# A change to a kernel

A Trainium2 kernel in raw Bass. Each change is traced through the code before it is run; then its result is given, and at the end why.

## The inputs

From the reference program:

~~~python
kernel_name = 'mk_adaln_d2_jaxref_r8_111f4b'
~~~

The reference program's inputs, by name, type and shape:

~~~text
L0_attn_x: float32 [8, 512, 128]
L0_attn_w_qkv: float32 [128, 384]
L0_attn_b_qkv: float32 [384]
L0_attn_w_proj: float32 [128, 128]
L0_attn_b_proj: float32 [128]
L0_ffn_W1: float32 [8, 256, 128]
L0_ffn_b1: float32 [8, 256]
L0_ffn_W2: float32 [8, 128, 256]
L0_ffn_b2: float32 [8, 128]
L0_ffn_Wg: float32 [8, 128]
L0_ffn_bg: float32 [8]
L0_c: float32 [8, 128]
L0_wmod: float32 [128, 768]
L1_attn_Wq: float32 [128, 768]
L1_attn_Wk: float32 [128, 768]
L1_attn_Wv: float32 [128, 1536]
L1_attn_Wg: float32 [128, 1536]
L1_attn_Wo: float32 [1536, 128]
L1_attn_conv_q: float32 [768, 4]
L1_attn_conv_k: float32 [768, 4]
L1_attn_conv_v: float32 [1536, 4]
L1_attn_Wgk: float32 [128, 12]
L1_attn_Wb: float32 [128, 12]
L1_attn_b_b: float32 [12]
L1_attn_A_log: float32 [12]
L1_attn_dt_bias: float32 [12]
L1_attn_g_norm_weight: float32 [128]
L1_ffn_router_w: float32 [128, 8]
L1_ffn_w1: float32 [128, 512]
L1_ffn_b1: float32 [512]
L1_ffn_w2: float32 [512, 128]
L1_ffn_b2: float32 [128]
L1_c: float32 [8, 128]
L1_wmod: float32 [128, 768]
~~~

## The kernel

This version passes the check below. Parts that the changes do not touch are left out, as marked.

~~~python
from contextlib import ExitStack
import concourse.bass as bass
from concourse import mybir
F32 = mybir.dt.float32
BF16 = mybir.dt.bfloat16
U32 = mybir.dt.uint32
ALU = mybir.AluOpType
ACT = mybir.ActivationFunctionType
AX = mybir.AxisListType
P = 128
MASKED = -1.0e30
ENTER, LEAVE = (0, 3), 4
EXP_LN = "natural_log_exp_and_others"
IN_ROW = {
# ... lines 15 to 19 left out
    "top_d": 1, "top_e": 1, "comb_ready": 1, "ct_ps": 1, "ct_sb": 1, "b2_ps": 1, "hid_ps": 16, "hid_sb": 16,
    "moe_ps": 8, "moe_acc": 8, "gb_ps": 1, "gb_z": 1, "gb_e": 1, "gk_ready": 1, "z_ps": 24, "tap0": 24, "taps": 24, "taps_added": 24,
    "qkv_t": 24, "vt_ps": 12, "v_tok": 12, "gm_ready": 4, "small_ps": 1, "kt_ps": 8, "qt_ps": 8, "dec_ready": 1,
    "k_sq": 8, "q_sq": 8, "k_ss": 4, "q_ss": 4, "k_norm": 4, "q_norm": 4, "beta_ready": 4, "v_scaled": 4, "kd_ready": 4, "lower_ps": 16, "l_ps": 12,
    "dt_ready": 12, "g_ps": 12, "gd_ready": 12, "qk2_ps": 12, "pt_ready": 12,
# ... lines 25 to 31 stand in the diff
    return b * IN_ROW[signal.name] + ahead * IN_ROW[signal.name] + k
def wide(ap, shape):
    return ap.unsqueeze(len(ap.shape)).to_broadcast(shape)
def adaln_two_layers(nc, L0_attn_x, L0_attn_w_qkv, L0_attn_b_qkv, L0_attn_w_proj, L0_attn_b_proj, L0_ffn_W1, L0_ffn_b1,
                     L0_ffn_W2, L0_ffn_b2, L0_ffn_Wg, L0_ffn_bg, L0_c, L0_wmod, L1_attn_Wq, L1_attn_Wk, L1_attn_Wv,
# ... lines 37 to 40 left out
    NT = T // P
# ... lines 42 to 47 left out
    HD, DK, DV = 12, 64, 128
    NP = HD // 2
    NG, GH = 3, 4
    NL, LH = 2, 6
    L_16, L_SB, L_PS = 3 * NL, 5 * NL, 8 * NL
    HS = [slice(0, 8, 2), slice(1, 8, 2), slice(8, 12)]
# ... lines 54 to 57 left out
    NQK, NCV = 2 * NP, 2 * NP + HD
    FT = L1_ffn_w1.shape[1] // P
    BS = 16
    NBK = P // BS
    with ExitStack() as ctx:
# ... lines 63 to 66 left out
        banks = ctx.enter_context(nc.psum_tensor("bank", [P, 8 * 512], F32))
        PS = [banks[:, 512 * i:512 * (i + 1)] for i in range(8)]
# ... lines 69 to 77 left out
        mask_q = sb("mask_q", [P, GH, P], BF16)
        mask_k = sb("mask_k", [P, GH, P], BF16)
# ... lines 80 to 87 left out
        wgate = sb("wgate", [P, HD * DV])
        w1 = sb("w1", [P, FT * P])
        w2 = sb("w2", [P, FT, D])
# ... lines 91 to 93 left out
        conv = sb("conv", [P, NCV, 4])
# ... lines 95 to 102 left out
        b1f = sb("b1f", [P, FT])
# ... lines 104 to 119 left out
        vq = sb("vq", [P, NQK * T + NT * HD * DV])
# ... lines 121 to 145 left out
        rb, qse, dl, ob = heads(rb_a), heads(qse_a), heads(dl_a), heads(ob_a)
        osq, og = rb, heads(t_a)
# ... lines 148 to 152 left out
        state = sb("state", [P, NP, DV])
# ... lines 154 to 158 left out
        def gate(c):
            return ogt if c + 1 < NT else bm2
# ... lines 161 to 172 left out
        fac = sb("fac", [P, 3, HD])
# ... lines 174 to 192 left out
        hid1 = arena[:, 0:FT * T].rearrange("p (j t) -> p j t", j=FT)
# ... lines 194 to 221 left out
        dve_step, act_step = sig("dve_step"), sig("act_step")
# ... lines 223 to 246 left out
        ks_ps, r_ready, qs_ps, qse_ready, yd_ps, dl_ready, pd_ps, o_ready, su_ps, sd_ready, s_ready = [sig(n) for n in (
            "ks_ps", "r_ready", "qs_ps", "qse_ready", "yd_ps", "dl_ready", "pd_ps", "o_ready", "su_ps", "sd_ready", "s_ready")]
        gt_ps, gate_ready, osq_ready, ot_ready, of_ready, on_ready, og_ready, og_ps, ogt_ready, wo_ps, wo_done = [
            sig(n) for n in ("gt_ps", "gate_ready", "osq_ready", "ot_ready", "of_ready", "on_ready", "og_ready", "og_ps",
                             "ogt_ready", "wo_ps", "wo_done")]
        rt_ps, rt_d, rt_e, rt_ready, f_ps, f_sb, f2_ps = [sig(n) for n in (
            "rt_ps", "rt_d", "rt_e", "rt_ready", "f_ps", "f_sb", "f2_ps")]
        ln_bank = PS[0]
        qk_banks, v_bank = PS[0:2], PS[2]
        y2_bank, proj_bank = PS[4], PS[5]
        max_banks, y_bank, yt_bank = [PS[0], PS[7]], PS[5], PS[7]
        HALF = [(t, range(h, h + n)) for t, n in enumerate((8, 4, 2, 2)) for h in range(0, HG, n)]
        NU = len(HALF)
        UNITS = [(t, range(hs.start + HG * i, hs.stop + HG * i)) for i in range(2) for t, hs in HALF]
        def unit_banks(u):
            return [(1, 3), (3, 5)][u % 2] if u < NU else [(3, 5), (6, 8)][(u - NU) % 2]
        def unit_scores(u):
            t, hs = UNITS[u]
            a, z = unit_banks(u)
            per_bank = len(hs) // 2
            pair = banks[:, 512 * a:512 * z].rearrange("p (i w) -> p i w", i=2)
            return pair[:, :, 0:per_bank * (t + 1) * P].rearrange("p i (h w) -> p i h w", h=per_bank)
        def score_t_bank(h, i):
            return PS[(3, 4, 6)[i] if h >= HG and h % 2 == 0 else i]
        logit_bank, comb_bank, b2_bank = PS[1], PS[0], PS[1]
        rt_bank = PS[0]
        def hid_bank(n):
            return PS[2 + n % 4]
        def moe_bank(e):
            return PS[6 + e % 2]
        gb_bank = PS[1]
        def z_bank(n):
            return PS[2 + n % 3]
        def vt_bank(i):
            return PS[6 + i % 2]
        dec_bank, few_banks = PS[5], [PS[0], PS[1], PS[5]]
        def k_banks(c):
            return [PS[6:8], few_banks, PS[2:4], PS[2:4]][c]
        def q_banks(c):
            return PS[0:2] if c else PS[6:8]
        def l_banks(c):
            return few_banks if c < 2 else PS[2:5]
        def g_banks(c):
            return few_banks if c < 2 else PS[0:3]
        def qk2_banks(c):
            return few_banks if c < 2 else PS[3:6]
# ... lines 293 to 299 stand in the diff
            return PS[s % 2 * 4 + g]
        def f_bank(j):
            return PS[6 + j % 2]
        f2_bank = PS[5]
        Z_LEAD = 3
# ... lines 305 to 312 left out
        first = [(name, 0) for name in ("mask", "keys", "key_scale", "gram", "queries", "query_scale", "attend")]
        second = [(name, 1) for name in ("keys", "queries", "key_scale", "query_scale", "mask")]
        pe_stages = ([("conv", 0)] + first[1:4] + [("conv", 1)] + first[4:] + [("conv", 2)] + second
                     + [("conv", 3), ("values", 0), ("gram", 1), ("attend", 1), ("conv", 4)])
        pe_stages += [("levels", 0), ("values", 1), ("keys", 2), ("queries", 2), ("key_part", 0), ("mask", 2), ("unknowns", 0), ("query_part", 0),
                      ("outputs", 0), ("gate_first", 0), ("gram", 2), ("attend", 2), ("gate", 0)]
        pe_stages += [("levels", 1), ("keys", 3), ("queries", 3), ("key_part", 1), ("mask", 3), ("unknowns", 1), ("query_part", 1),
                      ("outputs", 1), ("turn_out", 0), ("gram", 3), ("project", 0), ("attend", 3), ("gate_first", 1), ("gate", 1)]
        pe_stages += [("levels", 2), ("key_part", 2), ("query_part", 2), ("unknowns", 2),
                      ("outputs", 2), ("turn_out", 1), ("gate_first", 2), ("project", 1), ("gate", 2)]
        pe_stages += [("levels", 3), ("enter_norm", 1), ("gate_first", 3), ("gate", 3), ("enter_qkv", 1),
                      ("key_part", 3), ("query_part", 3), ("unknowns", 3), ("outputs", 3),
                      ("turn_out", 2), ("project", 2), ("turn_out", 3), ("project", 3)]
        act_stages = [("conv", 0)] + first + [("conv", 1)] + second + [("conv", 2), ("conv", 3)]
        act_stages += [("levels", 0), ("values", 1), ("keys", 2), ("queries", 2), ("mask", 2),
                       ("unknowns", 0), ("key_scale", 2), ("query_scale", 2), ("query_part", 0)]
        act_stages += [("gate", 0), ("levels", 1), ("rms", 0), ("keys", 3), ("queries", 3), ("mask", 3),
                       ("unknowns", 1), ("key_scale", 3), ("query_scale", 3), ("query_part", 1), ("project", 0)]
        act_stages += [("gate", 1), ("rms", 1), ("levels", 2), ("query_part", 2), ("unknowns", 2), ("project", 1)]
        act_stages += [("gate", 2), ("levels", 3), ("enter_stats", 1), ("rms", 2), ("enter_norm", 1), ("enter_h", 1), ("gate", 3),
                       ("enter_q", 1), ("enter_k", 1), ("enter_qkv", 1), ("query_part", 3), ("unknowns", 3),
                       ("square", 3), ("project", 2), ("rms", 3), ("scale", 3), ("project", 3)]
        dve_stages = [("conv", 0)] + first + [("conv", 1)] + second[:2] + [("subst", 0)] + second[2:] + [("conv", 2), ("gram", 1), ("attend", 1)]
        dve_stages += [("levels", 0), ("subst", 1), ("keys", 2), ("differences", 0), ("queries", 2), ("key_scale", 2),
                       ("outputs", 0), ("gram", 2), ("attend", 2)]
        dve_stages += [("levels", 1), ("rms", 0), ("subst", 2), ("differences", 1), ("keys", 3), ("queries", 3), ("scale", 0), ("key_scale", 3),
# ... lines 339 to 350 stand in the diff
            (w1[:, :], L1_ffn_w1), (w2[:, :, :], L1_ffn_w2.rearrange("(j p) n -> p j n", p=P)),
            (wgb[:, 0:HD], L1_attn_Wgk), (wgb[:, HD:2 * HD], L1_attn_Wb),
            (router0[:, :], L0_ffn_Wg.rearrange("e d -> d e")), (router1[:, :], L1_ffn_router_w),
            (conv[:, 0:NP, :], L1_attn_conv_q.rearrange("(n p) k -> p n k", p=P)),
            (conv[:, NP:NQK, :], L1_attn_conv_k.rearrange("(n p) k -> p n k", p=P)),
            (conv[:, NQK:NCV, :], L1_attn_conv_v.rearrange("(n p) k -> p n k", p=P)),
# ... lines 357 to 388 left out
        def _(pe):
# ... lines 390 to 393 left out
            for i, (l, j) in enumerate([(l, j) for l in range(2) for j in (0, 1, 3, 4)]):
                mm(PS[0][:, i * NB:(i + 1) * NB], wmod[:, l, j, :], c_t[:, l, :], start=True, stop=True)
            for l in range(2):
                last = mm(PS[1][0:NB, l * 2 * D:(l + 1) * 2 * D].rearrange("b (j d) -> b j d", j=2), c_t[:, l, :],
                          wmod[:, l, 2::3, :], start=True, stop=True)
            last.then_inc(prologue_ps, 1)
            def keep_warm(bank, n):
                for _ in range(n):
                    mm(PS[bank][:, :], ident_bf[:, :], mask_k[:, :, :].rearrange("p h w -> p (h w)"), start=True, stop=True)
# ... lines 403 to 409 left out
            def enter_qkv(b, ahead):
                pe.wait_ge(h_ready, at(b, h_ready, ENTER[ahead] + 1))
                if ahead:
                    pe.wait_ge(gate_ready, at(b, gate_ready, NG * (NT - 1)))
# ... lines 414 to 418 left out
            def scores(b, ahead, u):
                t, hs = UNITS[u]
                if u == 0:
                    pe.wait_ge(stacks_in[0], at(b, stacks_in[0], 32, ahead))
                    pe.wait_ge(v_ready, at(b, v_ready, 1, ahead))
                elif u == NU:
                    pe.wait_ge(stacks_in[1], at(b, stacks_in[1], 32, ahead))
                    pe.wait_ge(s_max, at(b, s_max, NU - 1, ahead))
                elif u != 1 and u != NU + 1:
                    pe.wait_ge(s_max, at(b, s_max, u - 1, ahead))
                e = (t + 1) * P
                per_bank = len(hs) // 2
                for i in range(2):
                    ps = PS[unit_banks(u)[0] + i][:, 0:per_bank * e].rearrange("p (h w) -> p h w", h=per_bank)
                    for j in range(per_bank):
                        h = hs[per_bank * i + j]
                        mm(ps[:, j, :], q_stack[:, h, t * P:e], k_stack[:, h, 0:e], start=(j == 0), stop=False)
                    last = mm(ps[:, :, t * P:e], ident_bf[:, :], mask_q[:, 0:per_bank, :], start=False, stop=True)
                last.then_inc(s_ps, 1)
            enter_norm(0, 0)
            enter_qkv(0, 0)
            pe.wait_ge(consts_in, CONSTS)
            pe.wait_ge(v_ready, 1)
            for i in range(2 * NW):
# ... lines 443 to 446 left out
                last = tr(PS[2 + n % 6][:, i % 4 * P:(i % 4 + 1) * P], raw[:, i % NW, :], ident[:, :])
                if i % 4 == 3:
                    last.then_inc(prologue_ps, 1)
            pe.wait_ge(weights_turned, 2 * NW // 4)
            for u in range(NU):
                scores(0, 0, u)
# ... lines 453 to 459 stand in the diff
                    pe.wait_ge(h_ready, at(b, h_ready, k + 1))
                def lower():
                    lowers[0] += 1
                    return at(b, lower_ps, lowers[0])
                def move_maxima(i):
                    pe.wait_ge(m_parts, at(b, m_parts, i + 1))
                    tr(max_banks[i][0:MR, 0:P // 2].bitcast(BF16), mparts[:, i, :, :].rearrange("p n m -> p (n m)"), ident_bf[:, :]).then_inc(m_ps, 1)
                def scores_t(h):
                    if h % HG == 0:
                        pe.wait_ge(m_in[h // HG], at(b, m_in[h // HG], 16))
                    for i, lot in enumerate(([0], [1], [2, 3])):
# ... lines 471 to 473 left out
                        elif h == HG:
                            pe.wait_ge(s_max, at(b, s_max, 2 * NU))
# ... lines 476 to 509 left out
                scores(b, 0, NU)
                scores(b, 0, NU + 1)
                move_maxima(0)
                keep_warm(5, 10)
                for u in range(NU + 2, NU + 6):
                    scores(b, 0, u)
                scores_t(0)
                scores(b, 0, NU + 6)
                scores_t(1)
                scores(b, 0, NU + 7)
                scores_t(2)
                scores(b, 0, NU + 8)
                scores(b, 0, NU + 9)
                scores_t(3)
                scores(b, 0, NU + 10)
# ... lines 525 to 607 left out
                def decays():
                    pe.wait_ge(gk_ready, at(b, gk_ready, 1))
                    steps_of = gk[:, :, :].rearrange("p c h -> p (c h)")
                    for k, mask in enumerate((upto, later, ones)):
                        last = mm(dec_bank[:, k * NT * HD:(k + 1) * NT * HD], mask[:, :], steps_of, start=True, stop=True)
                    last.then_inc(small_ps, 1)
                pe.wait_ge(wc_in, at(b, wc_in, 48))
                def convolve(i):
# ... lines 616 to 643 left out
                def keys(c):
# ... lines 645 to 648 left out
                    elif c > 2:
                        pe.wait_ge(gate_ready, at(b, gate_ready, NG * (c - 2)))
# ... lines 651 to 656 left out
                def mask(c):
# ... lines 658 to 685 left out
                def gram(c):
                    if c == 0:
                        n = pe_stops[0] + Z_LEAD
                        pe.wait_ge(taps, at(b, taps, n - 2))
                        keep_warm(2 + n % 3, 20)
                    if c < 2:
                        pe.wait_ge(dt_ready, at(b, dt_ready, NG * (c + 1)))
                    else:
                        pe.wait_ge(o_ready, at(b, o_ready, NG * (c - 1)))
# ... lines 695 to 700 left out
                def levels(c):
# ... lines 702 to 710 left out
                    else:
                        pe.wait_ge(o_ready, at(b, o_ready, NG * c))
                        pe.wait_ge(wo_done, at(b, wo_done, c - 1))
                    for s in range(8):
                        keep_warm(3, {3: 4, 4: 2, 6: 2}.get(s, 0))
                        for g in range(NL):
# ... lines 717 to 729 left out
                            for j in range(LH):
# ... lines 731 to 738 left out
                                for q in (0, DK) if s != 4 else (0,):
                                    r = slice(q, q + DK)
                                    up, low = slice(q, q + 32), slice(q + 32, q + DK)
# ... lines 742 to 755 left out
                def gate_first(c):
                    if c == 0:
                        pe.wait_ge(s_ready, at(b, s_ready, 3))
                    elif c == 2:
                        pe.wait_ge(o_ready, at(b, o_ready, NG * (c + 1)))
                    elif c + 1 == NT:
                        pe.wait_ge(wo_done, at(b, wo_done, c - 1))
                    gate_group(c, 0)
                def gate_proj(c):
# ... lines 765 to 768 left out
                    elif c + 1 < NT:
# ... lines 770 to 772 left out
                        pe.wait_ge(wo_done, at(b, wo_done, c))
                        gate_group(c, 2)
                    else:
                        pe.wait_ge(gate_ready, at(b, gate_ready, NG * c))
# ... lines 777 to 780 left out
                def state_products(c, first, done, banks):
                    sl = slice(c * P, (c + 1) * P)
# ... lines 783 to 791 left out
                def key_part(c):
# ... lines 793 to 798 left out
                    else:
                        pe.wait_ge(gate_ready, at(b, gate_ready, NG * (c if c + 1 < NT else NT)))
# ... lines 801 to 820 left out
                def outputs(c):
                    if c + 1 < NT:
                        pe.wait_ge(kd_ready, at(b, kd_ready, c + 1))
                        for i, lot in enumerate((range(0, 4), range(4, NP))):
                            pe.wait_ge(dl_ready, at(b, dl_ready, NG * c + (2 if i == 0 else 3)))
                            ps = su_banks[i]
                            for n in lot:
                                for s in range(2):
                                    last = mm(ps[DK * s:DK * (s + 1), n % 4 * DV:(n % 4 + 1) * DV], kd[:, c % 2, 2 * n + s, :],
# ... lines 830 to 833 left out
                    for g in range(NG):
                        if c + 1 == NT:
                            pe.wait_ge(dl_ready, at(b, dl_ready, NG * c + g + 1))
                        pe.wait_ge(qse_ready, at(b, qse_ready, NG * c + g + 1))
                        ps = low_banks[g]
                        for j, h in enumerate(range(HD)[HS[g]]):
# ... lines 840 to 847 stand in the diff
                        if c + 1 == NT:
                            pe.wait_ge(on_ready, at(b, on_ready, g + 1))
                        if g == 0 and c + 2 < NT:
                            pe.wait_ge(s_ready, at(b, s_ready, 2 * c + 5))
                        ps = og_banks[g]
                        for j in range(GH):
# ... lines 854 to 862 stand in the diff
                        last = mm(ps[:, 0:D], ogt[:, h, :], wo[:, h, :], start=(h == 0), stop=(h == HD - 1))
                    last.then_inc(wo_ps, 1)
                walk = {"conv": convolve, "values": values, "keys": keys, "queries": queries, "mask": mask, "gram": gram, "attend": attend,
                        "levels": levels, "project": project,
                        "gate_first": gate_first, "gate": gate_proj, "turn_out": turn_out, "key_part": key_part, "query_part": query_part,
                        "unknowns": unknowns, "outputs": outputs,
                        "enter_norm": lambda ahead: enter_norm(b, ahead), "enter_qkv": lambda ahead: enter_qkv(b, ahead)}
# ... lines 870 to 877 stand in the diff
                    last = mm(ps[:, t * NE:(t + 1) * NE], h_t[:, t * P:(t + 1) * P], router1[:, :], start=True, stop=True)
                last.then_inc(rt_ps, 1)
                for j in range(FT):
# ... lines 881 to 895 stand in the diff
        def _(dve):
            V = nc.vector
            pro = [0]
            def then(ins):
                pro[0] += 1
# ... lines 901 to 910 left out
            ps4 = PS[0][:, 0:8 * NB].rearrange("p (n k b) -> p n k b", k=2, b=NB)
# ... lines 912 to 914 left out
            then(V.tensor_copy(g_tmp, PS[1][0:NB, :]))
# ... lines 916 to 920 left out
            def turn_weights():
                for n in range(2 * NW // 4):
                    dve.wait_ge(prologue_ps, n + 2)
                    dst = w1t if n < NW // 4 else w2t
                    V.tensor_copy(dst[:, n % (NW // 4) * 4:n % (NW // 4) * 4 + 4, :],
                                  PS[2 + n % 6][:, :].rearrange("p (n m) -> p n m", m=P)).then_inc(weights_turned, 1)
# ... lines 927 to 964 left out
            def enter_qkv(b, ahead):
# ... lines 966 to 968 left out
            def row_max(b, ahead, u):
                t, hs = UNITS[u]
                dve.wait_ge(s_ps, at(b, s_ps, u + 1, ahead))
                dst = mx[:, hs.start:hs.stop, t].rearrange("p (i h) -> p i h", i=2)
                V.reduce_max(dst, unit_scores(u), AX.X).then_inc(s_max, 1)
            def split_maxima(b, ahead, i):
                m = mx[:, HG * i:HG * (i + 1), :].rearrange("p h c -> p (h c)")
                dve.wait_ge(s_max, at(b, s_max, NU * (i + 1), ahead))
# ... lines 977 to 988 left out
            enter_qkv(0, 0)
            turn_weights()
            for u in range(NU):
                row_max(0, 0, u)
            split_maxima(0, 0, 0)
            with dve.Fori(0, NB) as b:
# ... lines 995 to 1005 left out
                for u in range(NU, 2 * NU):
                    row_max(b, 0, u)
                split_maxima(b, 0, 1)
                for g in range(4):
# ... lines 1010 to 1013 left out
                    V.tensor_tensor(y_tok[:, :, 32 * g:32 * (g + 1)].rearrange("p c (h d) -> p c h d", d=DA), ps[:, :, :, 0:DA],
                                    wide(rec[:, :, :], [P, NT, 4, DA]), ALU.mult).then_inc(y_norm, 1)
# ... lines 1016 to 1094 left out
                def convolve(i):
                    for n in lots(tap_stops)[i]:
                        dve.wait_ge(tap0, at(b, tap0, n + 1))
                        ps, a = z_bank(n), acc[:, n % 4, :]
                        for k in (2, 3):
                            ins = V.scalar_tensor_tensor(a[:, k:T], ps[:, 0:T - k], conv[:, n, 3 - k:4 - k], a[:, k:T], ALU.mult, ALU.add)
# ... lines 1101 to 1118 left out
                def gram(c):
                    for g, hs in enumerate(HS):
# ... lines 1121 to 1128 left out
                        V.tensor_tensor(bms[c % 2][:, hs, :], g_banks(c)[g][:, :].rearrange("p (h t) -> p h t", h=GH), dt[:, hs, :], ALU.mult).then_inc(gd_ready, 1)
                def attend(c):
                    for g, hs in enumerate(HS):
                        dve.wait_ge(qk2_ps, at(b, qk2_ps, NG * c + g + 1))
                        V.tensor_tensor(pt[:, c % 2, hs, :], qk2_banks(c)[g][:, :].rearrange("p (h t) -> p h t", h=GH), dt[:, hs, :], ALU.mult).then_inc(pt_ready, 1)
# ... lines 1134 to 1148 left out
                def levels(c):
                    dve.wait_ge(t_in, at(b, t_in, 16 * 16 * (c + 1)))
                    for s in range(3):
                        for g in range(NL):
                            hs = slice(LH * g, LH * (g + 1))
                            dve.wait_ge(lv_ps, at(b, lv_ps, L_PS * c + NL * s + g + 1))
                            ps = level_bank(s, g)[:, 0:LH * DK].rearrange("p (h t) -> p h t", h=LH)
                            if s == 0:
                                if c == 0 and g == 0:
                                    dve.wait_ge(z_ps, at(b, z_ps, NCV))
                                ins = V.tensor_tensor(ub[:, hs, :], ps, mask16d[:, :].unsqueeze(1).to_broadcast([P, LH, DK]), ALU.mult)
                            elif s == 1:
# ... lines 1161 to 1164 left out
                                V.tensor_tensor(xw[0:DK, hs, 0:DK], x16[0:DK, hs, :], ps[0:DK], ALU.subtract)
                                ins = V.tensor_tensor(xw[DK:P, hs, DK:P], x16[DK:P, hs, :], ps[DK:P], ALU.subtract)
                            else:
                                ins = V.tensor_tensor(tw[:, hs, :], t16[:, hs, :], ps, ALU.subtract)
                            ins.then_inc(lv_16, 1)
                def differences(c):
# ... lines 1171 to 1177 left out
                def outputs(c):
                    if c + 1 < NT:
                        dve.wait_ge(sd_ready, at(b, sd_ready, c + 1))
                        for i in range(2):
# ... lines 1182 to 1184 left out
                            ns = slice(4 * i, min(4 * i + 4, NP))
                            n = ns.stop - ns.start
                            V.tensor_tensor(state[:, ns, :], su_banks[i][:, 0:n * DV].rearrange("p (n v) -> p n v", n=n), sdec[:, ns, :], ALU.add).then_inc(s_ready, 1)
                    for g, hs in enumerate(HS):
                        dve.wait_ge(pd_ps, at(b, pd_ps, NG * c + g + 1))
                        dve.wait_ge(qse_ready, at(b, qse_ready, NG * c + g + 1))
                        if c and g == 0:
                            dve.wait_ge(og_ready, at(b, og_ready, c))
                        V.tensor_tensor(ob[:, hs, :], low_banks[g][:, :].rearrange("p (h t) -> p h t", h=GH), qse[:, hs, :], ALU.add).then_inc(o_ready, 1)
                def rms(c):
                    dve.wait_ge(osq_ready, at(b, osq_ready, c + 1))
                    V.reduce_sum(fac[:, 0, :], osq, AX.X).then_inc(dve_step, 1)
                    dve.wait_ge(dve_step, step())
                    query_factor(c)
                def query_factor(c):
                    dve.wait_ge(q_norm, at(b, q_norm, c + 1))
                    V.tensor_scalar(fac[:, 1, :], rn[:, c, 0:HD], DK ** -0.5, None, ALU.mult).then_inc(dve_step, 1)
                    dve.wait_ge(dve_step, step())
                    V.tensor_tensor(fac[:, 2, :], fac[:, 1, :], fac[:, 1, :], ALU.mult).then_inc(dve_step, 1)
                    dve.wait_ge(dve_step, step())
                    V.tensor_tensor(fac[:, 0, :], fac[:, 0, :], fac[:, 2, :], ALU.mult).then_inc(ot_ready, 1)
                def square(c):
                    for g, hs in enumerate(HS):
                        dve.wait_ge(osq_ready, at(b, osq_ready, c + g + 1))
                        last = V.reduce_sum(fac[:, 0, hs], osq[:, hs, :], AX.X)
                    last.then_inc(dve_step, 1)
                    dve.wait_ge(dve_step, step())
                    query_factor(c)
                def scale(c):
# ... lines 1214 to 1233 stand in the diff
                    V.tensor_tensor(xs[:, c, :], xs[:, c, :], wide_x(c), ALU.add).then_inc(wo_done, 1)
                def wide_x(c):
                    return xn[:, c, :]
                walk = {"conv": convolve, "keys": keys, "queries": queries, "key_scale": key_scale, "gram": gram, "attend": attend, "subst": subst, "levels": levels, "differences": differences, "outputs": outputs, "rms": rms, "scale": scale,
                        "project": project}
                walk["square"] = square
                for stage in (enter_stats, enter_norm, enter_h, enter_qkv):
                    walk[stage.__name__] = lambda ahead, stage=stage: stage(b, ahead)
                for name, c in dve_stages:
                    if name in walk and (name, c) != ("rms", NT - 1):
                        walk[name](c)
                dve.wait_ge(wo_done, at(b, wo_done, NT))
                layer_norm(LEAVE, xs)
                top = small[:, 32:64].rearrange("p (c e) -> p c e", c=NT)
# ... lines 1248 to 1255 stand in the diff
                dve.wait_ge(dve_step, step())
                V.tensor_tensor(ex, logits, wide(tot, [P, NT, NE]), ALU.subtract).then_inc(rt_d, 1)
                dve.wait_ge(rt_e, at(b, rt_e, 1))
                V.reduce_sum(tot, ex, AX.X)
                for t in range(NT):
# ... lines 1261 to 1265 left out
                V.tensor_tensor(p2, top[:, :, 0:2], wide(r1, [P, NT, 2]), ALU.mult).then_inc(dve_step, 1)
# ... lines 1267 to 1271 left out
                V.tensor_tensor(p2, p2, wide(r1, [P, NT, 2]), ALU.mult).then_inc(dve_step, 1)
                dve.wait_ge(dve_step, step())
                V.tensor_tensor(tot, p2[:, :, 0], p2[:, :, 1], ALU.add).then_inc(rt_ready, 1)
                dve.wait_ge(rt_ready, at(b, rt_ready, 1))
                dve.wait_ge(b2_gated, at(b, b2_gated, 1))
                for t in range(NT):
# ... lines 1278 to 1284 stand in the diff
                    last = V.scalar_tensor_tensor(xn[:, t, :], f2_bank[:, t * D:(t + 1) * D], tot[:, t:t + 1], gates[:, 3, :], ALU.mult, ALU.mult)
# ... lines 1286 to 1292 stand in the diff
        def _(act):
            A = nc.scalar
            act.wait_ge(spare_made, 1)
            def flat(rows):
                return rows.rearrange("r h t -> (r h t)")
            n = (P - KS) * HA * T // P
# ... lines 1299 to 1309 left out
            def deviation(b, k):
                act.wait_ge(ln_var, at(b, ln_var, k + 1))
                A.activation(lnv[:, :], mv[:, 1, :], ACT.Ln, scale=1.0 / D, bias=eps5[:, 0:1]).then_inc(act_step, 1)
                act.wait_ge(act_step, step())
                A.activation(rstd[:, :], lnv[:, :], ACT.Exp, scale=-0.5).then_inc(ln_rstd, 1)
            def enter_stats(b, ahead):
                deviation(b, ENTER[ahead])
            def enter_qkv(b, ahead):
# ... lines 1318 to 1322 left out
            enter_qkv(0, 0)
# ... lines 1324 to 1328 left out
            with act.Fori(0, NB) as b:
# ... lines 1330 to 1340 left out
                for h in range(HA):
# ... lines 1342 to 1344 left out
                    for i, n in enumerate((T, T - P, T - 2 * P + P)):
                        act.wait_ge(st_ps, at(b, st_ps, 3 * h + i + 1))
                        A.activation(p_t[h // 4 % 2][:, h % 4, c0:c0 + n], score_t_bank(h, i)[:, 0:n], ACT.Exp, scale=SA).then_inc(p_ready, 1)
# ... lines 1348 to 1369 left out
                A.activation(zb, zb, ACT.Exp, scale=-1.0)
# ... lines 1371 to 1373 left out
                def first_tap(n):
# ... lines 1375 to 1377 left out
                    A.activation(acc[:, n % 4, :], z_bank(n)[:, :], ACT.Identity, scale=conv[:, n, 3:4])
                    A.activation(acc2[:, n % 3, 0:T - 1], z_bank(n)[:, 0:T - 1], ACT.Identity, scale=conv[:, n, 2:3]).then_inc(tap0, 1)
# ... lines 1380 to 1395 left out
                def convolve(i):
# ... lines 1397 to 1423 left out
                def key_scale(c):
# ... lines 1425 to 1427 left out
                    A.activation(rn[:, c, HD:2 * HD], ssq[:, c, HD:2 * HD], ACT.Exp, scale=0.5).then_inc(act_step, 1)
                    act.wait_ge(act_step, step())
                    A.activation(ssq[:, c, HD:2 * HD], ssq[:, c, HD:2 * HD], ACT.Exp, scale=-1.0).then_inc(k_norm, 1)
                def query_scale(c):
# ... lines 1432 to 1434 left out
                    A.activation(rn[:, c, 0:HD], ssq[:, c, 0:HD], ACT.Exp, scale=-0.5).then_inc(q_norm, 1)
                def mask(c):
                    for g in range(NG):
# ... lines 1438 to 1440 left out
                        A.activation(dt[:, GH * g:GH * (g + 1), :].rearrange("p h t -> p (h t)"), l_banks(c)[g][:, :], ACT.Exp).then_inc(dt_ready, 1)
                def levels(c):
                    lower = [(slice(32, 64), slice(0, 32)), (slice(96, P), slice(64, 96))]
                    for s in range(3, 8):
                        for g in range(NL):
                            hs = slice(LH * g, LH * (g + 1))
# ... lines 1447 to 1462 left out
                def gate_silu(c):
                    nc.scalar.preload_act_table_set("silu_and_others")
                    for g in range(NG):
                        act.wait_ge(gt_ps, at(b, gt_ps, NG * c + g + 1))
                        if c == 2 and g == 0:
                            act.wait_ge(wo_ps, at(b, wo_ps, c))
                        A.activation(gate(c)[:, GH * g:GH * (g + 1), :].rearrange("p h v -> p (h v)"), gate_banks(c)[g][:, :], ACT.Silu).then_inc(gate_ready, 1)
# ... lines 1470 to 1477 left out
                def unknowns(c):
                    for g in range(NG):
                        act.wait_ge(yd_ps, at(b, yd_ps, NG * c + g + 1))
                        A.copy(dl[:, HS[g], :], high_banks[g][:, :].rearrange("p (h v) -> p h v", h=GH)).then_inc(dl_ready, 1)
                def square(c):
                    for g, hs in enumerate(HS):
                        act.wait_ge(o_ready, at(b, o_ready, NG * c + g + 1))
                        A.activation(osq[:, hs, :], ob[:, hs, :], ACT.Square).then_inc(osq_ready, 1)
                def rms(c):
                    act.wait_ge(ot_ready, at(b, ot_ready, c + 1))
                    A.activation(fac[:, 0, :], fac[:, 0, :], ACT.Ln, scale=1.0 / DV, bias=eps5[:, 0:1]).then_inc(act_step, 1)
                    act.wait_ge(act_step, step())
                    A.activation(fac[:, 2, :], fac[:, 0, :], ACT.Exp, scale=-0.5).then_inc(of_ready, 1)
                def project(c):
                    act.wait_ge(o_ready, at(b, o_ready, NG * (c + 1)))
                    for g in range(NG):
                        act.wait_ge(og_ps, at(b, og_ps, NG * c + g + 1))
                        A.copy(ogt[:, GH * g:GH * (g + 1), :], og_banks[g][:, :].rearrange("p (h t) -> p h t", h=GH)).then_inc(ogt_ready, 1)
                walk = {"conv": convolve, "values": values, "keys": keys, "queries": queries, "key_scale": key_scale, "query_scale": query_scale,
                        "mask": mask, "levels": levels, "gate": gate_silu, "query_part": query_part, "unknowns": unknowns, "square": square, "rms": rms, "project": project,
                        "enter_stats": lambda ahead: enter_stats(b, ahead), "enter_qkv": lambda ahead: enter_qkv(b, ahead)}
                for name, c in act_stages:
                    if name in walk:
                        walk[name](c)
                layer_norm(LEAVE)
                act.wait_ge(rt_d, at(b, rt_d, 1))
                A.activation(small[:, 64:96], small[:, 64:96], ACT.Exp).then_inc(rt_e, 1)
                for j in range(FT):
# ... lines 1506 to 1511 left out
        def _(pool):
            G = nc.gpsimd
# ... lines 1514 to 1518 left out
            def keep(ap, pattern, base, step, fill, op=ALU.is_ge):
                return G.affine_select(out=ap, in_=ap, compare_op=op, fill=fill, base=base, pattern=pattern, channel_multiplier=step)
            m16 = mask16[:, :].rearrange("p (q k i) -> p q k i", q=4, k=2)
            G.memset(ident[:, :], 0.0)
            G.memset(ident_bf[:, :], 0.0)
            G.memset(ones[:, :], 1.0)
            G.memset(v_pad[:, 1:32 - DA], 0.0)
            G.memset(v_pad[:, 0:1], 1.0)
            G.memset(later[:, :], 1.0)
            G.memset(upto[:, :], 1.0)
            G.memset(mask_q[:, :, :], 0.0)
            G.memset(mask_k[:, :, :], 0.0)
            G.memset(m16[:, :, 0, :], 1.0)
            G.memset(m16[:, :, 1, :], 0.0)
            G.memset(eye16[:, :], 0.0)
            G.memset(eps5[:, :], 1e-5)
            then(G.memset(eps6[:, :], 1e-6))
            G.memset(eye16[:, 0:BS * BS:BS + 1], 1.0)
# ... lines 1537 to 1540 left out
            keep(mask_q[:, :, :], [[0, GH], [-1, P]], 0, 1, MASKED)
            keep(mask_k[:, :, :], [[0, GH], [1, P]], 0, -1, MASKED)
            then(keep(mask16[:, :].rearrange("p (q i) -> p q i", q=4), [[-32, 4], [0, 32]], -16, 1, 0.0))
            G.iota(iota8[:, :], pattern=[[1, NE]], base=0, channel_multiplier=0, allow_small_or_imprecise_dtypes=True)
            then(keep(mask16[:, :].rearrange("p (q i) -> p q i", q=4), [[32, 4], [0, 32]], 31, -1, 0.0))
            G.tensor_copy(mask16d[0:DK, :], mask16[0:DK, 0:DK])
            G.tensor_copy(mask16d[DK:P, :], mask16[DK:P, DK:P]).then_inc(masks_made, 1)
            def parts(b, ahead, i):
# ... lines 1549 to 1552 left out
                G.tensor_tensor(qkp[:, i, 0, :], f, one, ALU.mult).then_inc(qk_parts, 1)
                pool.wait_ge(qk_parts, at(b, qk_parts, PARTS * i + 1, ahead))
                G.tensor_tensor(rest[:, :], f, qkp[:, i, 0, :], ALU.subtract).then_inc(rest_made, 1)
                pool.wait_ge(rest_made, at(b, rest_made, 2 * i + 1, ahead))
                G.tensor_tensor(qkp[:, i, 1, :], rest[:, :], one, ALU.mult).then_inc(qk_parts, 1)
                pool.wait_ge(qk_parts, at(b, qk_parts, PARTS * i + 2, ahead))
                G.tensor_tensor(rest[:, :], rest[:, :], qkp[:, i, 1, :], ALU.subtract).then_inc(rest_made, 1)
                pool.wait_ge(rest_made, at(b, rest_made, 2 * i + 2, ahead))
                G.tensor_tensor(qkp[:, i, 2, :], rest[:, :], one, ALU.mult).then_inc(qk_parts, 1)
                pool.wait_ge(qk_parts, at(b, qk_parts, PARTS * i + 3, ahead))
            def enter_q(b, ahead):
                parts(b, ahead, 0)
            def enter_k(b, ahead):
                parts(b, ahead, 1)
            def enter_qkv(b, ahead):
# ... lines 1568 to 1572 left out
                G.tensor_tensor(v32[:, :, :, DA:32], pad, pad, ALU.mult).then_inc(v_pads, 1)
            enter_q(0, 0)
            enter_k(0, 0)
            enter_qkv(0, 0)
            pool.wait_ge(consts_in, CONSTS)
            with pool.Fori(0, NB) as b:
                pool.wait_ge(gates_in, at(b, gates_in, 16))
                G.tensor_tensor(gated[:, 1, :], b2f[:, :], gates[:, 3, :], ALU.mult).then_inc(b2_gated, 1)
                G.tensor_tensor(gated[:, 0, :], bproj[:, :], gates[:, 0, :], ALU.mult).then_inc(bp_gated, 1)
                pool.wait_ge(bp_gated, at(b, bp_gated, 1))
                pool.wait_ge(ln_xn, at(b, ln_xn, 1))
                G.tensor_tensor(xin[:, :, :], xin[:, :, :], gated[:, 0, :].unsqueeze(1).to_broadcast([P, NT, D]), ALU.add).then_inc(x_biased, 1)
                def convolve(i):
                    for n in lots(add_stops)[i]:
                        pool.wait_ge(taps, at(b, taps, n + 1))
                        G.tensor_tensor(acc[:, n % 4, 1:T], acc[:, n % 4, 1:T], acc2[:, n % 3, 0:T - 1], ALU.add).then_inc(taps_added, 1)
                def mask(c):
# ... lines 1590 to 1593 left out
                    G.tensor_tensor(gm[:, :, :], upto[:, :].unsqueeze(1).to_broadcast([P, HD, P]), wide(gk[:, c, :], [P, HD, P]), ALU.mult).then_inc(gm_ready, 1)
                def scale_decays(c):
                    pool.wait_ge(beta_ready, at(b, beta_ready, c + 1))
                    for g in range(NG):
                        hs = slice(GH * g, GH * (g + 1))
                        pool.wait_ge(dt_ready, at(b, dt_ready, NG * c + g + 1))
                        G.tensor_tensor(dt[:, hs, :], dt[:, hs, :], wide(beta[:, c, hs], [P, GH, P]), ALU.mult).then_inc(dt_scaled, 1)
                def gram(c):
                    for g, hs in enumerate(HS if c < 2 else ()):
# ... lines 1603 to 1605 left out
                        G.tensor_tensor(bms[c % 2][:, hs, :], bms[c % 2][:, hs, :], wide(beta[:, c, hs], [P, GH, P]), ALU.mult).then_inc(bm_ready, 1)
# ... lines 1607 to 1610 left out
                    G.tensor_tensor(kd[:, c % 2, :, :], ktok.rearrange("p (h d) -> p h d", d=DK), wide(dec[:, c, 1, :], [P, HD, DK]), ALU.mult).then_inc(kd_ready, 1)
                def decay_state(c):
                    if c + 1 < NT:
                        pool.wait_ge(s_ready, at(b, s_ready, 2 * c + 1))
                        G.tensor_tensor(sdec, state[:, :, :], wide(dec_end[:, c, :], [P, NP, DV]), ALU.mult).then_inc(sd_ready, 1)
                def levels(c):
                    if c == 0:
# ... lines 1618 to 1620 left out
                        G.tensor_tensor(xw[DK:P, :, 0:DK], zero, zero, ALU.mult).then_inc(x_zero, 1)
                        pool.wait_ge(x_zero, at(b, x_zero, 1))
                def scale_queries(c):
                    pool.wait_ge(pt_ready, at(b, pt_ready, NG * (c + 1)))
                    G.tensor_tensor(pt[:, c, :, :], pt[:, c, :, :], wide(beta[:, c, :], [P, HD, P]), ALU.mult).then_inc(pt_scaled, 6)
                def scale_v(c):
                    pool.wait_ge(v_tok, at(b, v_tok, HD))
                    pool.wait_ge(k_norm, at(b, k_norm, c + 1))
                    G.tensor_tensor(v_all[:, c, :, :], v_all[:, c, :, :], wide(rn[:, c, HD:2 * HD], [P, HD, DV]), ALU.mult).then_inc(v_scaled, 1)
                def rms(c):
# ... lines 1631 to 1645 stand in the diff
                    if name in walk and (name, c) != ("rms", NT - 1):
                        walk[name](c)
        @block.sync
        def _(sp):
            def tokens(b, ahead):
                sp.wait_ge(xin_free, at(b, xin_free, 1, ahead))
                sp.dma_start(xin[:, :, :], L0_attn_x[bass.ds((b + ahead) % NB, 1), :, :].rearrange("a (c p) d -> p (a c) d", p=P)).then_inc(x_in, 16)
            def enter_parts(b, ahead):
# ... lines 1654 to 1663 left out
                for i in range(2):
                    for stack, source, out in zip((q_stack, k_stack), stack_rows, parts_out):
                        if i == 0:
                            sp.wait_ge(out, at(b, out, IN_ROW[out.name], ahead))
                        hs = slice(8 * i, 8 * i + 8)
                        sp.dma_start(stack[:, hs, :], source[:, hs, :]).then_inc(stacks_in[i], 16)
# ... lines 1670 to 1687 left out
            with sp.Fori(0, NB) as b:
# ... lines 1689 to 1695 left out
                nq, nv = HD * DK, HD * DV
# ... lines 1697 to 1701 left out
                for c in range(NT):
# ... lines 1703 to 1706 left out
                    for q in range(NBK):
                        r = slice(BS * q, BS * (q + 1))
# ... lines 1709 to 1715 left out
                    for q in range(NBK):
                        r, d = slice(BS * q, BS * (q + 1)), slice(BS * q % DK, BS * q % DK + BS)
# ... lines 1718 to 1744 left out
~~~

## The check

Each version is built for the chip and then run in the instruction-level simulator with its race detector on. The run must end, and the outputs must be finite and agree with the reference within bounds. A version can fail by a data race, a semaphore race, a deadlock, NaN or inf, wrong values, a read of memory that it has not written, or a refusal by the build. The simulator fills memory that was never written with NaN and refuses most reads of bytes that still belong to an earlier tile. The race detector takes semaphore waits and drains, with what follows from them, as order. Queue order serves between TensorE's matmuls and transposes, except in the row-tile case below; on another engine it does not order a compute instruction's write after an earlier compute instruction's read, whatever the distance. It also counts as data races, when nothing orders them, two engines on one PSUM bank and 32-partition quadrant, reads included; two matmuls from different row tiles of one tiling mode into one bank and quadrant; and two Pool instructions in which different Q7 cores both read or both write the same 16 partitions, the cores being counted from each operand's start partition. A wait on an engine's compute instruction covers its earlier compute instructions. Most reads of SBUF or PSUM bytes last written under another tensor's name are refused, padding included.

## Change 1, to the kernel above

~~~diff
--- before.py
+++ after.py
@@ -25,7 +25,7 @@
     "bm_ready": 6, "dt_scaled": 6, "pt_scaled": 12, "b_out": 512, "b_in": 64, "t_ready": 4, "t_out": 128, "t_in": 1024, "x_zero": 1, "lv_ps": 64, "lv_16": 24,
     "lv_sb": 40, "ks_ps": 12, "r_ready": 12, "qs_ps": 12, "qse_ready": 12, "yd_ps": 12, "dl_ready": 12, "pd_ps": 12,
     "o_ready": 12, "su_ps": 6, "sd_ready": 3, "s_ready": 7, "gt_ps": 12, "gate_ready": 12, "osq_ready": 6,
-    "ot_ready": 4, "of_ready": 4, "on_ready": 3, "og_ready": 6, "og_ps": 12, "ogt_ready": 12, "wo_ps": 4,
+    "ot_ready": 4, "of_ready": 4, "on_ready": 3, "og_ready": 3, "og_ps": 12, "ogt_ready": 12, "wo_ps": 4,
     "wo_done": 4, "rt_ps": 1, "rt_d": 1, "rt_e": 1, "rt_ready": 1, "f_ps": 4, "f_sb": 4, "f2_ps": 1,
 }
 def at(b, signal, k, ahead=0):
@@ -293,7 +293,7 @@
         low_banks, high_banks, ks_banks, su_banks = PS[0:3], PS[3:6], PS[5:8], PS[6:8]
         og_banks = PS[5:8]
         def wo_bank(c):
-            return PS[6] if c + 1 < NT else PS[0]
+            return [PS[6], PS[6], PS[1], PS[0]][c]
         def gate_banks(c):
             return [[PS[7], PS[6], PS[2]], [PS[7], PS[2], PS[6]], [PS[2], PS[7], PS[6]], [PS[3], PS[6], PS[7]]][c]
         def level_bank(s, g):
@@ -339,12 +339,12 @@
                        ("outputs", 1), ("gram", 3), ("project", 0), ("attend", 3), ("rms", 1)]
         dve_stages += [("levels", 2), ("subst", 3), ("differences", 2), ("scale", 1), ("outputs", 2), ("project", 1)]
         dve_stages += [("levels", 3), ("enter_stats", 1), ("rms", 2), ("enter_norm", 1), ("enter_h", 1), ("scale", 2), ("enter_qkv", 1),
-                       ("differences", 3), ("outputs", 3), ("square", 3), ("project", 2), ("scale", 3), ("project", 3)]
+                       ("differences", 3), ("outputs", 3), ("square", 3), ("scale", 3), ("project", 2), ("project", 3)]
         pool_stages = [("mask", 0), ("conv", 0), ("gram", 0), ("mask", 1), ("conv", 1), ("gram", 1), ("mask", 2)]
         pool_stages += [("levels", 0), ("scale_v", 0), ("decay_state", 0), ("scale_queries", 0), ("scale_v", 1), ("scale_decays", 2),
                         ("scale_queries", 1), ("gram", 2), ("mask", 3), ("scale_v", 2), ("rms", 0)]
         pool_stages += [("decay_state", 1), ("scale_decays", 3), ("rms", 1), ("gram", 3), ("scale_v", 3)]
-        pool_stages += [("decay_state", 2), ("rms", 2), ("enter_q", 1), ("enter_k", 1), ("enter_qkv", 1), ("scale", 3)]
+        pool_stages += [("decay_state", 2), ("rms", 2), ("enter_qkv", 1), ("enter_q", 1), ("enter_k", 1)]
         const_loads = [
             (wproj[:, :], L0_attn_w_proj),
             (wo[:, :, :], L1_attn_Wo.rearrange("(h v) n -> v h n", h=HD)), (wgate[:, :], L1_attn_Wg),
@@ -453,7 +453,7 @@
             with pe.Fori(0, NB) as b:
                 lowers = [0]
                 def layer_norm(k):
-                    bank, n = {1: (7, 22), 2: (5, 24), LEAVE: (7, 12)}[k]
+                    bank, n = {1: (7, 22), 2: (5, 24), LEAVE: (7, 2)}[k]
                     keep_warm(bank, n)
                     transpose_norm(b, k)
                     keep_warm(bank, 4)
@@ -840,8 +840,6 @@
                             last = mm(ps[:, j * P:(j + 1) * P], pt[:, c % 2, h, :], dl[:, h, :], start=True, stop=True)
                         last.then_inc(pd_ps, 1)
                 def turn_out(c):
-                    if c + 1 == NT:
-                        keep_warm(7, 4)
                     if c + 1 < NT:
                         pe.wait_ge(og_ready, at(b, og_ready, c + 1))
                     for g in range(NG):
@@ -854,9 +852,6 @@
                             last = tr(ps[:, j * P:(j + 1) * P], og[:, GH * g + j, :], ident[:, :])
                         last.then_inc(og_ps, 1)
                 def project(c):
-                    if c + 1 == NT:
-                        scores(b, 1, 0)
-                        scores(b, 1, 1)
                     ps = wo_bank(c)
                     pe.wait_ge(ogt_ready, at(b, ogt_ready, NG * (c + 1)))
                     for h in range(HD):
@@ -870,8 +865,10 @@
                 for name, c in pe_stages:
                     if name in walk:
                         walk[name](c)
-                scores(b, 1, 2)
-                scores(b, 1, 3)
+                keep_warm(7, 8)
+                pe.wait_ge(wo_done, at(b, wo_done, NT - 1))
+                scores(b, 1, 0)
+                scores(b, 1, 1)
                 layer_norm(LEAVE)
                 ps = rt_bank
                 for t in range(NT):
@@ -881,15 +878,14 @@
                     if j >= 2:
                         pe.wait_ge(f_sb, at(b, f_sb, j - 1))
                     mm(f_bank(j)[:, :], w1[:, j * P:(j + 1) * P], h_t[:, :], start=True, stop=True).then_inc(f_ps, 1)
-                    if j:
-                        scores(b, 1, 3 + j)
+                    scores(b, 1, 2 + j)
                 pe.wait_ge(f_sb, at(b, f_sb, FT))
                 ps = f2_bank
                 for t in range(NT):
                     for j in range(FT):
                         last = mm(ps[:, t * D:(t + 1) * D], hid1[:, j, t * P:(t + 1) * P], w2[:, j, :], start=(j == 0), stop=(j == FT - 1))
                 last.then_inc(f2_ps, 1)
-                for u in range(7, NU):
+                for u in range(2 + FT, NU):
                     scores(b, 1, u)
                     keep_warm(7, 2)
         @block.vector
@@ -1214,20 +1210,17 @@
                     dve.wait_ge(of_ready, at(b, of_ready, c + 1))
                     V.tensor_tensor(fac[:, 1, :], fac[:, 1, :], fac[:, 2, :], ALU.mult).then_inc(dve_step, 1)
                     dve.wait_ge(dve_step, step())
+                    for g in range(NG):
+                        dve.wait_ge(gate_ready, at(b, gate_ready, NG * c + g + 1))
+                        if g == 0 and c + 1 == NT:
+                            dve.wait_ge(og_ps, at(b, og_ps, NG * c))
+                        for h in range(GH * g, GH * (g + 1)):
+                            last = V.scalar_tensor_tensor(og[:, h, :], ob[:, h, :], fac[:, 1, h:h + 1], gate(c)[:, h, :], ALU.mult, ALU.mult)
+                        if c + 1 == NT:
+                            last.then_inc(on_ready, 1)
                     if c + 1 < NT:
-                        dve.wait_ge(gate_ready, at(b, gate_ready, NG * (c + 1)))
-                        for h in range(HD):
-                            last = V.scalar_tensor_tensor(og[:, h, :], ob[:, h, :], fac[:, 1, h:h + 1], gate(c)[:, h, :], ALU.mult, ALU.mult)
                         last.then_inc(og_ready, 1)
-                    else:
-                        for g in range(NG):
-                            dve.wait_ge(og_ready, at(b, og_ready, c + g + 1))
-                            hs = slice(GH * g, GH * (g + 1))
-                            V.tensor_tensor(og[:, hs, :], og[:, hs, :], wide(fac[:, 1, hs], [P, GH, DV]), ALU.mult).then_inc(on_ready, 1)
                 def project(c):
-                    if c + 1 == NT:
-                        row_max(b, 1, 0)
-                        row_max(b, 1, 1)
                     dve.wait_ge(wo_ps, at(b, wo_ps, c + 1))
                     V.tensor_tensor(wide_x(c), wo_bank(c)[:, 0:D], gates[:, 2, :], ALU.mult).then_inc(dve_step, 1)
                     dve.wait_ge(dve_step, step())
@@ -1248,8 +1241,8 @@
                 ex = small[:, 64:96].rearrange("p (c e) -> p c e", c=NT)
                 tot, r1 = small[:, 96:100], small[:, 100:104]
                 p2 = small[:, 104:112].rearrange("p (c i) -> p c i", c=NT)
-                row_max(b, 1, 2)
-                row_max(b, 1, 3)
+                row_max(b, 1, 0)
+                row_max(b, 1, 1)
                 dve.wait_ge(rt_ps, at(b, rt_ps, 1))
                 logits = rt_bank[:, 0:NT * NE].rearrange("p (c e) -> p c e", c=NT)
                 V.reduce_max(tot, logits, AX.X).then_inc(dve_step, 1)
@@ -1278,7 +1271,7 @@
                     last = V.scalar_tensor_tensor(xs[:, t, :], gated[:, 1, :], tot[:, t:t + 1], xs[:, t, :], ALU.mult, ALU.add)
                 last.then_inc(dve_step, 1)
                 dve.wait_ge(dve_step, step())
-                for u in range(4, 7):
+                for u in range(2, 2 + FT):
                     row_max(b, 1, u)
                 dve.wait_ge(f2_ps, at(b, f2_ps, 1))
                 for t in range(NT):
@@ -1286,7 +1279,7 @@
                 last.then_inc(dve_step, 1)
                 dve.wait_ge(dve_step, step())
                 V.tensor_tensor(xs[:, :, :], xs[:, :, :], xn[:, :, :], ALU.add).then_inc(x_done, 1)
-                for u in range(7, NU):
+                for u in range(2 + FT, NU):
                     row_max(b, 1, u)
                 split_maxima(b, 1, 0)
         @block.scalar
@@ -1631,15 +1624,7 @@
                     pool.wait_ge(yd_ps, at(b, yd_ps, NG * (c + 1)))
                     pool.wait_ge(o_ready, at(b, o_ready, NG * (c + 1)))
                     G.tensor_tensor(osq, ob, ob, ALU.mult).then_inc(osq_ready, 1)
-                def scale(c):
-                    for g in range(NG):
-                        hs = slice(GH * g, GH * (g + 1))
-                        pool.wait_ge(gate_ready, at(b, gate_ready, NG * c + g + 1))
-                        if g == 0:
-                            pool.wait_ge(o_ready, at(b, o_ready, NG * NT))
-                        pool.wait_ge(og_ps, at(b, og_ps, NG * c))
-                        G.tensor_tensor(og[:, hs, :], ob[:, hs, :], gate(c)[:, hs, :], ALU.mult).then_inc(og_ready, 1)
-                walk = {"conv": convolve, "mask": mask, "gram": gram, "levels": levels, "scale_v": scale_v, "decay_state": decay_state, "scale_decays": scale_decays, "scale_queries": scale_queries, "rms": rms, "scale": scale,
+                walk = {"conv": convolve, "mask": mask, "gram": gram, "levels": levels, "scale_v": scale_v, "decay_state": decay_state, "scale_decays": scale_decays, "scale_queries": scale_queries, "rms": rms,
                         "enter_qkv": lambda ahead: enter_qkv(b, ahead), "enter_q": lambda ahead: enter_q(b, ahead),
                         "enter_k": lambda ahead: enter_k(b, ahead)}
                 for name, c in pool_stages:
~~~

### Trace

1. The hunks, in the diff's order.
- `og_ready` goes from 6 to 3 per image.
- `wo_bank(2)` moves from PS[6] to PS[1].
- DVE runs `("scale", 3)` before `("project", 2)`. Pool loses `("scale", 3)` and runs `enter_qkv` before `enter_q` and `enter_k`.
- `keep_warm` counts change: LEAVE 12 to 2, and the 4 in `turn_out(3)` are removed.
- PE `project(3)` loses score units 0 and 1. They follow the stage walk, behind a `keep_warm(7, 8)` and a wait on `wo_done` for 3. Units 2..5 go into the FFN loop, the rest after it.
- DVE `scale` writes `og` for every c, with per-group `gate_ready` waits. The `row_max` calls move to match.
- Pool `scale` is deleted.

2. Semaphore totals. `og_ready` is now incremented only under `if c + 1 < NT`, so c=0,1,2 give 3, equal to the new row. `turn_out(c)` waits for c+1 = 1,2,3, and DVE `outputs(c)` waits for c = 1,2,3. `on_ready` gets one increment per group at c=3, total 3, as its row says, and PE waits for 1,2,3. One engine increments each of them, in order. The counts agree in every iteration of b.

3. Is `og` overwritten while PE still transposes chunk 2? DVE waits `dve.wait_ge(og_ps, at(b, og_ps, NG * c))`, 9 at c=3, before group 0. PE's ninth increment is on the last `tr` of `turn_out(2)`. For c=1 and c=2, `scale` comes after `project(0)` and `project(1)`, whose `wo_ps` waits follow the PE transposes. All overwrites of `og` are ordered.

4. Are the inputs of `scale(3)` complete? `ob` was written by DVE itself, and the Trainium skill's page on VectorE says queue order is no protection for a read after a write. `square(3)` waits for `osq_ready` up to 6, and ACT raises it only after `o_ready` 12, so the `ob` writes are complete. `fac[:, 1]` is behind `step()`; `fac[:, 2]` is behind `of_ready` 4. `gate(3)` is `bm2`, written by ACT, behind `gate_ready` 10,11,12; groups 0..3, 4..7 and 8..11 match both ACT's and DVE's slices. The operation and its operand forms are those already used for c<3, legal on this engine.

5. Does the earlier start for c<3 expose `og`? The wait moved from `gate_ready` 3c+3 to 3c+1, 3c+2 and 3c+3. Between `gate_first(0)` and `gate(0)` PE runs only gram 2 and attend 2, and DVE waits for their results in its own `("gram", 2)` and `("attend", 2)` before `scale(0)`. For c=1 nothing lies between; for c=2 only `project(1)`, which reads `ogt` and `wo`, and DVE's `project(1)` waits for `wo_ps` 2. Before c=3, step 3 orders the write. No reader of `og` is freed by the lost part of the wait.

6. Is there a cycle at the tail?
- PE: outputs 3, turn_out 2 (`og_ready` 3, from `scale(2)`), project 2 (`ogt_ready` 9), turn_out 3 (`on_ready`), project 3.
- ACT: square 3, project 2 (`og_ps` 9), rms 3 (`ot_ready` 4), project 3.
- DVE: outputs 3, square 3, scale 3 (`of_ready` 4, `og_ps` 9), project 2 (`wo_ps` 3), project 3.

`turn_out(2)` and ACT's `project(2)` need nothing from `scale(3)`. `of_ready` 4 then arrives, and `on_ready` follows. PE `project(2)` writes a bank whose DVE reader comes later, but PE does not wait for that reader before `turn_out(3)`. The chain runs through.

7. Is PS[1] free when `project(2)` writes it? It held low bank 1, read by DVE in `outputs(3)`. PE waits for `ogt_ready` 9, and ACT's increments 7..9 come after its `square(3)` wait for `o_ready` 12. That reader is finished. While DVE reads PS[1] for wo chunk 2, PE writes PS[5:8] in `turn_out(3)` and PS[0] in `project(3)`. Those are different banks, so the bank-and-quadrant rule of the Trainium skill's PSUM page is not touched. PS[6] of chunk 1 was released by `gate(2)`'s wait for `wo_done` 2.

8. The next writer of PS[1] is `scores(b, 1, 0)`, banks 1 and 2. The added `pe.wait_ge(wo_done, at(b, wo_done, NT - 1))` asks for 3, incremented after DVE's read of chunk 2. PS[2] was last read in `outputs(3)`. Unit 1 takes PS[3:5], last read by ACT in gate 3 and `unknowns(3)`, both before `ogt_ready` 12, which `project(3)` waits for. `keep_warm(7, 8)` writes PS[7], whose reader was ACT `project(3)`, also under `ogt_ready` 12. This place closes too.

9. Score units. NU = 1+2+4+4 = 11; `f_ps` at 4 per image gives FT = 4. PE: 0,1, then j=0..3 give 2,3,4,5, then 6..10. DVE: 0,1, then 2..5, then 6..10. Each unit appears once, in the same order on both. Unit 2 waits for `s_max` 1 and unit 3 for 2, met by row_max 0 and 1 before DVE's `rt_ps` wait. Unit 4 at j=2 waits for `s_max` 3, that is row_max(2), after the routing. Routing needs `rt_ps`, already issued, and `rt_e` from ACT, which comes before ACT's FFN part. Unit 5 waits for 4. DVE waits for `f2_ps` only after row_max(5), whose scores PE has issued. No cycle. Banks 1 to 4 do not meet PS[0], PS[5] or f banks 6 and 7; the late `keep_warm(7, 2)` comes after `f_sb` FT.

10. Waits lost with Pool `scale`: `gate_ready`, `o_ready` 12 and `og_ps` 9. Pool goes sooner to `gates_in` of the next image. The DVE reads of `gated` come after the deleted stage anyway, so that stage never protected them. `xin` is behind `ln_xn`, `gm` behind next-image work. `bm2` and `ob` now have DVE as reader, and DVE's `wo_ps` 4 wait through `on_ready` covers those reads before any later rewriting.

11. Pool reordering. Could `enter_qkv` before `enter_q` hang or overwrite live bytes? Its increments (`v_pads`) and the parts increments (`qk_parts`, `rest_made`) are separate, and each part waits on its own counts. DVE's and ACT's `enter_qkv` precede their tails in stage order. The opening waits of Pool's `enter_qkv` and `parts`, and the memory under `v32`, are left out. No printed line shows a dependency of V on the parts, yet an alias there cannot be excluded.

12. Weighing. The printed lines yield no fault. The riskiest new access is chunk 2's product in PS[1]: the write is ordered by `ogt_ready` 9 behind ACT's `o_ready` 12, and the overwrite by the `wo_done` 3 wait. The remaining doubt is Pool's earlier write of the V pads. The forecast is that the version passes.

Verdict before the run: it passes the check (chance of passing: 83 in 100).

### Result

The version passed the check. It also gave the right result on a Trainium2 chip.

## Why change 1 passed

A near version failed with a data race:

~~~text
PsumBankConflict: PSUM bank conflict (core 0): PE WRITE(bank) and the earlier DVE READ(bank) both use PSUM bank 6, partitions 0-31, and nothing orders them: the earlier instruction is DVE instruction #585 and engine PE is only synchronized with DVE instructions through #580.
Prior Instruction I-4540 : DVE TensorTensor wait:S[wo_ps]>=R[DVE_tmp_2988] out=[dt.float32@xn_set+256:[[512, 128], [1, 128]]] in=[dt.float32@bank_set+3072:[[4096, 128], [1, 128]], dt.float32@gates_set+256:[[512, 128], [1, 128]]] op=AluOpType.mult  update:S[dve_step]++1
[cut]
~~~

From that version to this one:

~~~diff
--- before.py
+++ after.py
@@ -294,5 +294,5 @@
         og_banks = PS[5:8]
         def wo_bank(c):
-            return PS[6] if c + 1 < NT else PS[0]
+            return [PS[6], PS[6], PS[1], PS[0]][c]
         def gate_banks(c):
             return [[PS[7], PS[6], PS[2]], [PS[7], PS[2], PS[6]], [PS[2], PS[7], PS[6]], [PS[3], PS[6], PS[7]]][c]
@@ -867,4 +867,5 @@
                         walk[name](c)
                 keep_warm(7, 8)
+                pe.wait_ge(wo_done, at(b, wo_done, NT - 1))
                 scores(b, 1, 0)
                 scores(b, 1, 1)
~~~

The weak point is chunk 2's projection bank. DVE now runs `("scale", 3)` before `("project", 2)`, so the `on_ready` waits in PE's `turn_out(3)` no longer cover DVE's read of `wo_bank(2)`. In the earlier kernel `scale(3)` followed `project(2)`, so they did.

The near version kept chunk 2 in PS[6]. Its message names the DVE read at `bank_set+3072` (6 × 512), with `xn_set+256`, chunk 2. The PE instruction is not named: likely a transpose of `turn_out(3)` into `og_banks` = PS[5:8]. PE being synchronized only through #580, before #585, fits that.

Here `return [PS[6], PS[6], PS[1], PS[0]][c]` puts that read in PS[1], which neither `turn_out(3)` nor `project(3)` writes. PS[1]'s previous reader, DVE `outputs(3)`, finishes before `ogt_ready` 9, since ACT's `square(3)` waits for `o_ready` 12 first. Its next writer, `scores(b, 1, 0)` in banks 1 and 2, is held by the added `pe.wait_ge(wo_done, at(b, wo_done, NT - 1))`, that is 3. PS[1] without that wait: not run.

The deciding rule, two engines on one bank and quadrant need an order, is in the message and in the Trainium skill's PSUM page.

The trace in hindsight. The forecast was right. Steps 7 and 8 decided it: they separate PS[1] from PS[5:8] and PS[0], and close the next write with `wo_done` 3. Step 6 had already stated that PE does not wait for chunk 2's DVE reader before `turn_out(3)`, which is the near version's race. Steps 10 and 11 rested partly on left-out lines: the next image's waits around `gm`, the opening waits of Pool's `enter_qkv` and `parts`, and the memory under `v32`. The pass in the simulator settles those doubts for the checked orders; on the chip one right result is all that is shown.

To carry over. When a stage is moved ahead of another on one engine, check which PSUM reads its semaphore used to cover for a later writer. If a bank is changed to make up for it, check both the new bank's last reader and its next writer.
